# A change to a kernel

A Trainium2 kernel in raw Bass. Each change is traced through the code before it is run; then its result is given, and at the end why.

## The inputs

From the reference program:

~~~python
kernel_name = 'mk_metaformer_d1_conv_nhwc256_r2_9c6d52'
~~~

The reference program's inputs, by name, type and shape:

~~~text
x: float32 [1, 256, 64, 128]
L0_conv_protein_pair: float32 [1, 256, 256, 64]
L0_conv_compound_pair: float32 [1, 64, 64, 64]
L0_conv_z_mask: float32 [1, 256, 64, 1]
L0_conv_ln_w: float32 [128]
L0_conv_ln_b: float32 [128]
L0_conv_lnc_w: float32 [64]
L0_conv_lnc_b: float32 [64]
L0_conv_gate_w: float32 [128, 64]
L0_conv_gate_b: float32 [64]
L0_conv_lin_w: float32 [128, 64]
L0_conv_lin_b: float32 [64]
L0_conv_eg_w: float32 [128, 128]
L0_conv_eg_b: float32 [128]
L0_conv_as_w: float32 [64, 128]
L0_conv_as_b: float32 [128]
L0_ffn_Wr: float32 [128, 8]
L0_ffn_br: float32 [8]
L0_ffn_ln_g: float32 [8, 128]
L0_ffn_ln_b: float32 [8, 128]
L0_ffn_W1: float32 [8, 128, 512]
L0_ffn_b1: float32 [8, 512]
L0_ffn_W2: float32 [8, 512, 128]
L0_ffn_b2: float32 [8, 128]
~~~

## The kernel

This version passes the check below. Parts that the changes do not touch are left out, as marked.

~~~python
import numpy as np
import concourse.bass as bass
from concourse import mybir
from contextlib import ExitStack
f32 = mybir.dt.float32
bf16 = mybir.dt.bfloat16
ALU = mybir.AluOpType
ACT = mybir.ActivationFunctionType
AX = mybir.AxisListType
P = 128
NP, NC, E, C = 256, 64, 128, 64
IC = NP // P
TG = 4
GROUPS = IC * NC // TG
# ... lines 15 to 31 stand in the diff
BATCHES = ((0, 0, NC), (1, 0, SPLIT), (1, SPLIT, NC))
AHEAD = 7
BIG = 3.0e38
f16 = mybir.dt.float16
i32 = mybir.dt.int32
u32 = mybir.dt.uint32
def pipeline(eng, count, unroll, stages, depth=2, before=None, after=None):
    longest = max(max(lag) if isinstance(lag, tuple) else lag for lag, _ in stages)
    peel = -(-(longest + depth) // unroll)
    def step(n, u, top):
        for lag, stage in stages:
            if isinstance(lag, tuple):
                at_work = [not isinstance(n, int) or 0 <= n - l < top for l in lag]
                if any(at_work):
                    stage(n, u, at_work)
                continue
            if isinstance(n, int) and not 0 <= n - lag < top:
                continue
            stage(n - lag, (u - lag) % unroll)
    for n in range(peel * unroll):
        if before and n % unroll == 0:
            before(n)
        step(n, n % unroll, count)
    if after:
        assert after[0] >= count - 1
    with eng.Fori(peel, count // unroll) as t:
        if before:
            before(t * unroll)
        for u in range(unroll):
            step(t * unroll + u, u, count)
    if after and after[0] == count - 1:
        after[1]()
    for n in range(count, count + longest):
        if before and n % unroll == 0:
            before(n)
# ... lines 67 to 72 stand in the diff
            eng.wait_ge(sem, base)
# ... lines 74 to 80 stand in the diff
        def sem(name):
            return ctx.enter_context(nc.semaphore(name))
        PPb = sb("PPb", [P, P, IC * C])
# ... lines 84 to 88 left out
        rows = sb("rows", [P, NC, ROW])
        xr = rows[:, :, :].rearrange("p j r -> p (j r)")[:, 0:8 * TG * E].rearrange("p (s t e) -> p s t e", s=8, t=TG)
        work = sb("work", [P, 5632])
# ... lines 92 to 116 left out
        ones3 = sb("ones3", [3, P], bf16)
        ident = sb("ident", [P, P])
        K8 = sb("K8", [P, NE])
# ... lines 120 to 122 left out
        brow = ABTf[0:1, 1024:1408].bitcast(bf16).rearrange("p (r n) -> p r n", r=3)
        brow2 = ABTf[0:1, 1408:1792].bitcast(bf16).rearrange("p (r n) -> p r n", r=3)
# ... lines 125 to 162 stand in the diff
        W1s = flat[:, 8192:12288].rearrange("p (e h) -> p e h", e=NE)
        W2s = flat[:, 12288:16384].rearrange("p (e k d) -> p e k d", e=NE, k=HC)
        b1r = CPz[0:1, :, :].rearrange("p c j -> p (c j)")
# ... lines 166 to 190 stand in the diff
            "w_loaded v_setup p_setup t_setup b3_dma cp_loaded cp_done "
# ... lines 192 to 194 left out
            "x1T_psum x1T_copied x1_kept logit_psum logit_done "
# ... lines 196 to 202 stand in the diff
        g_loaded = [sem(f"g_loaded{u}") for u in range(4)]
        pp_loaded = [sem(f"pp_loaded{u}") for u in range(IC)]
# ... lines 205 to 212 stand in the diff
        block = ctx.enter_context(nc.Block())
        x3 = x.rearrange("o (p h) j e -> (o h) p j e", p=P)
        g4 = g_dram.rearrange("p (n q) -> p n q", n=GROUPS)
        NW = 17
        out_rows = out.rearrange("o i j e -> (o i j) e")
        @block.sync
        def _(sp):
# ... lines 220 to 235 left out
            def pp_piece(h, n):
                sp.dma_start(PPb[:, bass.ds(n * 8, 8), :], ppv[:, h, bass.ds(n * 8, 8), :]).then_inc(pp_loaded[h], 16)
            xg = x3.rearrange("h p (n t) e -> h p n (t e)", t=TG)
            cpv = cp.rearrange("o j k c -> k (o j) c")
            def load_x(n, u):
                wait_reuse(sp, s.x_norm, n, 8)
                wait_reuse(sp, s.x_norm2, n, 8)
                sp.dma_start(xr[:, u, :, :].rearrange("p t e -> p (t e)"),
                             xg[bass.ds(n // GH, 1), :, bass.ds(n % GH, 1), :].rearrange("h p n q -> p (h n q)")).then_inc(x_loaded[u], 16)
                if u % 2:
                    pp_piece(0, n // 2)
                if u % 4 == 0:
                    for q in range(2):
# ... lines 249 to 255 stand in the diff
                        sp.wait_ge(g_stored[v], 16 * (GROUPS // 4))
                else:
                    sp.wait_ge(s.tail_done, 1)
                sp.wait_ge(s.blk_done, 8 * (h + 1))
                def load_gates(n, u):
                    wait_reuse(sp, s.x1_kept, n, 4, GH * h)
                    wait_reuse(sp, s.x1T_psum, n, 4, GH * h)
                    sp.dma_start(gr[:, u, :, :].rearrange("p t e -> p (t e)"),
                                 g4[:, bass.ds(n + GH * h, 1), :].rearrange("p a q -> p (a q)")).then_inc(g_loaded[u], 16)
                    sp.dma_start(xk[:, u, :, :].rearrange("p t e -> p (t e)"),
                                 xg[h:h + 1, :, bass.ds(n, 1), :].rearrange("h p n q -> p (h n q)")).then_inc(g_loaded[u], 16)
# ... lines 267 to 270 left out
            sp.dma_start(W1s, W1.rearrange("e d h -> d e h")).then_inc(fw_loaded, 16)
            sp.dma_start(W2s, W2.rearrange("e (k p) d -> p e k d", p=P)).then_inc(fw_loaded, 16)
            sp.dma_start(b1r, b1.rearrange("(o e) d -> o (e d)", o=1)).then_inc(fw_loaded, 16)
# ... lines 274 to 311 stand in the diff
            pool.memset(meanw[:, :], 1.0 / P).then_inc(s.p_setup, 1)
            pool.memset(run[:, :], 0.0).then_inc(s.p_setup, 1)
            pool.wait_ge(s.p_setup, 11)
            pool.affine_select(out=ident[:, :], in_=ident[:, :], compare_op=ALU.not_equal, fill=1.0,
                               base=0, pattern=[[-1, P]], channel_multiplier=1).then_inc(s.p_setup, 1)
            pool.tensor_copy(K8[:, :], K8i).then_inc(s.p_setup, 1)
            pool.tensor_copy(IG[:, :], IGi[:, :]).then_inc(s.p_setup, 1)
            pool.tensor_copy(tau[:, :], taui[:, :]).then_inc(s.p_setup, 1)
            pool.affine_select(out=tri[:, :], in_=tri[:, :], compare_op=ALU.is_ge, fill=0.0,
                               base=-1, pattern=[[1, P]], channel_multiplier=-1).then_inc(s.p_setup, 1)
# ... lines 322 to 335 left out
            for h in range(IC):
# ... lines 337 to 362 left out
                else:
# ... lines 364 to 368 left out
                    for i in range(STEPS):
# ... lines 370 to 374 left out
                        if i >= GH:
# ... lines 376 to 405 stand in the diff
            for r in range(3):
                act.dma_start(zb3[r:r + 1, :], brow[:, r, :]).then_inc(s.b3_dma, 16)
                act.dma_start(ab3[r:r + 1, :], brow2[:, r, :]).then_inc(s.b3_dma, 16)
            def norm_x(n, u):
# ... lines 410 to 412 left out
                for t in (2, 3):
                    i = act.activation(zh[:, g, t, :], xr[:, u, t, :], ACT.Identity, bias=shift[:, w, g, t - 2:t - 1],
                                       scale=rs2[:, w, g * TG + t:g * TG + t + 1])
# ... lines 416 to 439 left out
            for h in range(IC):
# ... lines 441 to 475 left out
                def weights(b):
                    _, j0, j1 = BATCHES[b]
# ... lines 478 to 485 left out
                if h:
# ... lines 487 to 492 left out
                    act.activation(gbT, ps[7][:, 0:2 * NE], ACT.Copy).then_inc(s.gb_kept, 1)
                    act.wait_ge(s.gb_kept, 1)
                    for e in range(NE):
                        a = act.activation(Am[:, e, :], ident[:, :], ACT.Identity, bias=gbT[:, NE + e:NE + e + 1], scale=gbT[:, e:e + 1])
                    a.then_inc(s.am_done, 1)
                weights(2 * h)
# ... lines 499 to 516 stand in the diff
            dve.memset(asz[:, :, :], 0.0).then_inc(s.v_setup, 1)
# ... lines 518 to 526 left out
            dve.tensor_tensor(rowv[:, 3, 0:E], ps[1][0:1, 0:E], rowv[:, 1, 0:E], ALU.add).then_inc(s.v_setup, 1)
# ... lines 528 to 589 left out
            dve.wait_ge(s.p_setup, 16)
            dve.tensor_scalar(gbM[:, 0:NE], ident[0:2 * NE, 0:NE], SCALE, None, ALU.mult)
            dve.tensor_tensor(gbM[:, NE:], ident[0:2 * NE, NE:2 * NE], ident[0:2 * NE, 0:NE], ALU.subtract).then_inc(s.gbM_step, 1)
            dve.wait_ge(s.gbM_step, 1)
# ... lines 594 to 600 stand in the diff
            def choose(b):
                h, j0, j1 = BATCHES[b]
                nj, c = j1 - j0, choices[b]
                tails = [TAIL * b]
                def tail(i):
                    i.then_inc(s.tail, 1)
                    tails[0] += 1
                    dve.wait_ge(s.tail, tails[0])
                over = lambda a, shape: a.rearrange("p (t o) -> p t o", o=1).broadcast_to(shape)
# ... lines 610 to 617 left out
                for r in range(2):
# ... lines 619 to 622 left out
                    if r == 0:
                        tail(dve.tensor_tensor(c.oh, k8, bc(c.m12[:, S1, :]), ALU.is_equal))
                        tail(dve.scalar_tensor_tensor(L[:, j0:j1, :], c.oh, -BIG, L[:, j0:j1, :], ALU.mult, ALU.add))
                dve.tensor_tensor(c.m12[:, DL, :], c.m12[:, M2, :], c.m12[:, M1, :], ALU.subtract)
# ... lines 627 to 641 stand in the diff
                tail(dve.tensor_copy(tot[:, :], c.rank[:, :, nj - 1:nj].rearrange("p g o -> p (g o)")))
                dve.tensor_scalar(c.base, IG[:, :], float(CAP), -1.0, ALU.mult, ALU.add)
                sh, dv = (rows[:, j0:j1, q:q + 1].rearrange("p j o -> p (j o)") for q in (SH, RS))
                tail(dve.tensor_tensor(sh, sh, dv, ALU.mult))
                dve.tensor_tensor(c.base, c.base, run[:, :], ALU.add)
# ... lines 647 to 662 stand in the diff
                dve.tensor_scalar(rows[:, j0:j1, WLO:WHI + 1], rows[:, j0:j1, WLO:WHI + 1], 1.0 / SCALE, None, ALU.mult).then_inc(s.tail_done, 1)
            for h in range(IC):
                dve.wait_ge(s.blk_copied, 8 * h + 8)
                g0 = GH * h
# ... lines 667 to 702 left out
                def deviations(i, u, at_work):
# ... lines 704 to 707 left out
                    if at_work[1]:
                        at = bass.ds((i - X1LAG - 1) * TG, TG)
# ... lines 710 to 720 left out
                def gate_b(n, u4):
                    dve.wait_ge(s.as_done, n + (1 + g0))
# ... lines 723 to 725 left out
                    dve.wait_ge(s.as_mul, n + (1 + g0))
                    dve.tensor_tensor(gr[:, u4, :, :], gr[:, u4, :, :], xk[:, u4, :, :], ALU.add).then_inc(s.x1_done, 1)
# ... lines 728 to 731 left out
            def step(i):
# ... lines 733 to 770 stand in the diff
                i = dve.scalar_tensor_tensor(W2h[:, e, 1, :, :], W2s[:, e, :, :], SCALE, W2h[:, e, 0, :, :], ALU.mult, ALU.subtract)
# ... lines 772 to 776 left out
            for r in range(3):
                fstep(dve.tensor_copy(b2p[:, r, :], b2s))
# ... lines 779 to 812 stand in the diff
            pe.wait_ge(s.p_setup, 16)
# ... lines 814 to 832 left out
                i.then_inc(s.proj_done, 1)
# ... lines 834 to 842 stand in the diff
                        pe.wait_ge(s.blk_done, 8 * h)
# ... lines 844 to 873 left out
                g0 = GH * h
# ... lines 875 to 895 left out
                def logit(n, u):
                    pe.wait_ge(s.x1T_copied, n + (1 + g0))
                    wait_reuse(pe, s.logit_done, n, 1, g0)
# ... lines 899 to 906 left out
                    pe.wait_ge(s.gb_kept, 1)
# ... lines 908 to 915 stand in the diff
                if e >= 4:
                    pe.wait_ge(s.f_step, 2 + e - 4)
                pe.matmul(ps[e % 4][:, :], Am[:, e, :], W1s[:, e, :], start=True, stop=False)
                pe.matmul(ps[e % 4][:, :], mean16, b1r[:, e * H:(e + 1) * H], start=False, stop=True).then_inc(s.ft_setup, 1)
# ... lines 920 to 972 stand in the diff
    nc = bacc.Bacc("TRN2", target_bir_lowering=False, num_devices=1)
    arrays, args = {}, []
    for name in INS:
# ... lines 976 to 987 stand in the diff
    + ["L0_ffn_" + n for n in "Wr br ln_g ln_b W1 b1 W2 b2".split()]
~~~

## The check

Each version is built for the chip and then run in the instruction-level simulator with its race detector on. The run must end, and the outputs must be finite and agree with the reference within bounds. A version can fail by a data race, a semaphore race, a deadlock, NaN or inf, wrong values, a read of memory that it has not written, or a refusal by the build. The simulator fills memory that was never written with NaN and refuses most reads of bytes that still belong to an earlier tile. The race detector takes semaphore waits and drains, with what follows from them, as order. Queue order serves between TensorE's matmuls and transposes, except in the row-tile case below; on another engine it does not order a compute instruction's write after an earlier compute instruction's read, whatever the distance. It also counts as data races, when nothing orders them, two engines on one PSUM bank and 32-partition quadrant, reads included; two matmuls from different row tiles of one tiling mode into one bank and quadrant; and two Pool instructions in which different Q7 cores both read or both write the same 16 partitions, the cores being counted from each operand's start partition. A wait on an engine's compute instruction covers its earlier compute instructions. Most reads of SBUF or PSUM bytes last written under another tensor's name are refused, padding included.

## Change 1, to the kernel above

~~~diff
--- before.py
+++ after.py
@@ -15,17 +15,19 @@
 GH = GROUPS // IC
 NE, D, H = 8, 128, 512
 HC = H // P
-NPAIR = NE * (NE - 1) // 2
 N = NP * NC
-RB = 2
-TR = RB * P
-CAP = N + TR
-CT = CAP // TR
-RING = 4
-TILES = -(-((N + NPAIR * (TR - 1)) // TR) // RING) * RING
+LISTS = 2
+NG = LISTS * NE
+CAP = N + P
+CT = CAP // P
+HALVES = 2
+RING = 6
+CUT = -(-((N + (NE - 1) * (P - 1)) // P) // HALVES)
+TILES = LISTS * CUT
 SCALE = 16.0
 ROW = D + 8
-R1, RS, SH, WLO, WHI, TOK = range(D, D + 6)
+ROW2 = ROW + D
+R1, RS, SH, WLO, WHI, TOK, POS = range(D, D + 7)
 X1LAG = 4
 STEPS = GH + X1LAG
 SPLIT = 28
@@ -67,6 +69,30 @@
         step(n, n % unroll, count)
         if after and after[0] == n:
             after[1]()
+def two_lists(eng, stages, depth, before=None):
+    longest = max(lag for lag, _ in stages)
+    def step(n, u):
+        for lag, stage in stages:
+            if isinstance(n, int) and not 0 <= n - lag < TILES:
+                continue
+            stage(n - lag, (u - lag) % RING, int(n - lag >= CUT) if isinstance(n, int) else now[0])
+    def single(n0, n1):
+        for n in range(n0, n1):
+            if before and n % RING == 0:
+                before(n)
+            step(n, n % RING)
+    now = [0]
+    at = 0
+    for now[0], start, end in ((0, longest + depth, CUT), (1, CUT + longest, TILES)):
+        first, last = -(-start // RING), end // RING
+        single(at, first * RING)
+        with eng.Fori(first, last) as t:
+            if before:
+                before(t * RING)
+            for u in range(RING):
+                step(t * RING + u, u)
+        at = last * RING
+    single(at, TILES + longest)
 def wait_reuse(eng, sem, n, depth, base=0):
     if isinstance(n, int) and n < depth:
         if base:
@@ -74,7 +100,7 @@
         return
     eng.wait_ge(sem, n + (base - depth + 1))
 def build(nc, x, pp, cp, z_mask, ln_w, ln_b, lnc_w, lnc_b, gate_w, gate_b, lin_w, lin_b, eg_w, eg_b,
-          as_w, as_b, Wr, br, ffn_g, ffn_b, W1, b1, W2, b2, pairs, out, g_dram, row_dram):
+          as_w, as_b, Wr, br, ffn_g, ffn_b, W1, b1, W2, b2, out, g_dram, row_dram, row2_dram):
     with ExitStack() as ctx:
         def sb(name, shape, dt=f32):
             return ctx.enter_context(nc.sbuf_tensor(name, shape, dt))
@@ -125,38 +151,42 @@
         Wraw = ABTf[:, 1792:2048]
         xk = ABTf[:, 0:2048].rearrange("p (s t e) -> p s t e", s=4, t=TG)
         L = work[:, 3072:3584].rearrange("p (j e) -> p j e", e=NE)
-        M1, M2, S1, S2, DL, LT, PA, PB, PT, PID = range(10)
+        M1, M2, S1, S2, DL, LT, PA, PB, PT, PU = range(10)
         idx = sb("idx", [P, NC], u32)
-        tot = sb("tot", [P, NPAIR], bf16)
-        run = sb("run", [P, NPAIR])
-        IG = sb("IG", [P, NPAIR])
-        IGi = work[:, 5568:5568 + NPAIR].bitcast(i32)
-        pairT = sb("pairT", [P, 2, NPAIR])
+        tot = sb("tot", [P, NG], bf16)
+        run = sb("run", [P, NG])
+        IG = sb("IG", [P, NG])
+        IGi = work[:, 5568:5568 + NG].bitcast(i32)
         tri = sb("tri", [P, P], bf16)
         allone = sb("allone", [P, P], bf16)
         meanw = sb("meanw", [P, P])
-        pad = work[:, 1536:1536 + RB * ROW].rearrange("p (b r) -> p b r", b=RB)
+        pad = work[:, 2048:2048 + ROW2]
         tokid = sb("tokid", [P, IC, NC], i32)
-        tau = sb("tau", [P, 1])
-        taui = work[:, 5608:5609].bitcast(i32)
-        nti = work[:, 0:2 * NPAIR].bitcast(i32).rearrange("p (v g) -> p v g", v=2)
-        ntf = work[:, 64:64 + 8 * NPAIR].rearrange("p (v g) -> p v g", v=8)
-        Q = work[:, 320:328]
+        tau = sb("tau", [P, HALVES])
+        taui = work[:, 5608:5608 + HALVES].bitcast(i32)
+        nti = work[:, 0:2 * NG].bitcast(i32).rearrange("p (v g) -> p v g", v=2)
+        ntf = work[:, 64:64 + 3 * NG].rearrange("p (v g) -> p v g", v=3)
+        below = work[:, 128:128 + HALVES * NG].rearrange("p (b g) -> p b g", b=HALVES)
+        ends_below = work[:, 192:192 + HALVES * NG].rearrange("p (b g) -> p b g", b=HALVES)
+        NQ = HALVES * LISTS
+        group, passed, Q = work[:, 256:256 + NQ], work[:, 264:264 + NQ], work[:, 272:272 + 2 * NQ]
         gbM = sb("gbM", [2 * NE, 2 * NE])
-        TAIL, FSTEPS = 27, 15
-        first_row = work[0:1, 512:512 + P].bitcast(i32)
-        experts = work[0:1, 768:768 + 2 * P + 4].bitcast(i32).rearrange("p (n v) -> p n v", v=2)
+        TAIL, FSTEPS = 25, 15
+        first_row = work[0:1, 1024:1024 + HALVES * TILES].bitcast(i32).rearrange("p (n b) -> p n b", b=HALVES)
+        EFRONT = 3
+        EROWS = TILES + EFRONT + RING
+        experts = work[0:1, 1408:1408 + HALVES * EROWS].bitcast(i32).rearrange("p (n b) -> p n b", b=HALVES)
         class Choice:
             def __init__(self, space, nj, eqs, oh, rank, ohp, keep, m12, base):
                 def take(start, size):
                     return space[:, start:start + size]
                 self.eqs = take(eqs, NE * nj).rearrange("p (j e) -> p j e", e=NE)
                 self.oh = take(oh, NE * nj).rearrange("p (j e) -> p j e", e=NE)
-                self.rank = take(rank, NPAIR * nj).rearrange("p (g j) -> p g j", g=NPAIR)
-                self.ohp = take(ohp, NPAIR * nj // 2).bitcast(bf16).rearrange("p (g j) -> p g j", g=NPAIR)
-                self.keep = take(keep, NPAIR * nj // 2).bitcast(bf16).rearrange("p (g j) -> p g j", g=NPAIR)
+                self.rank = take(rank, NG * nj).rearrange("p (g j) -> p g j", g=NG)
+                self.ohp = take(ohp, NG * nj // 2).bitcast(bf16).rearrange("p (g j) -> p g j", g=NG)
+                self.keep = take(keep, NG * nj // 2).bitcast(bf16).rearrange("p (g j) -> p g j", g=NG)
                 self.m12 = take(m12, 10 * nj).rearrange("p (v j) -> p v j", v=10)
-                self.base = take(base, NPAIR)
+                self.base = take(base, NG)
         flat = PPb[:, :, :].rearrange("p a b -> p (a b)")
         W1h = flat[:, 0:4096].bitcast(f16).rearrange("p (e r h) -> p e r h", e=NE, r=2)
         W2h = flat[:, 4096:8192].bitcast(f16).rearrange("p (e r k d) -> p e r k d", e=NE, r=2, k=HC)
@@ -166,25 +196,22 @@
         ABf = AB[:, :, :, :].rearrange("p h c j -> p (h c j)")
         b2s = ABf[0:1, 0:NE * D]
         b2p = ABf[0:1, 1024:2560].bitcast(bf16).rearrange("p (r n) -> p r n", r=3)
-        b23 = ABf[0:3, 2560:3072].bitcast(bf16)
-        nk = NPAIR * SPLIT // 2
+        b23 = ABf[:, 2560:3072].bitcast(bf16)
+        nk = NG * SPLIT // 2
         at = 4480 + 2 * NE * SPLIT
         choices = [Choice(work, NC, 0, 512, 1024, 2816, 3712, 4608, 5376),
                    Choice(ABf, SPLIT, 4480, 4480 + NE * SPLIT, at, at + 2 * nk, at + 3 * nk, at + 4 * nk, at + 4 * nk + 10 * SPLIT),
                    Choice(work, NC - SPLIT, 0, 512, 1024, 2816, 3712, 4608, 5376)]
-        at += 4 * nk + 10 * SPLIT + NPAIR
-        choices[2].keep = ABf[:, at:at + NPAIR * (NC - SPLIT) // 2].bitcast(bf16).rearrange("p (g j) -> p g j", g=NPAIR)
+        at += 4 * nk + 10 * SPLIT + NG
+        choices[2].keep = ABf[:, at:at + NG * (NC - SPLIT) // 2].bitcast(bf16).rearrange("p (g j) -> p g j", g=NG)
         gbn = ABf[0:2 * NE, 3072:3200]
         gbT = ABf[:, 3200:3216]
         Am = ABf[:, 3328:4352].rearrange("p (e m) -> p e m", e=NE)
-        Hf = ABf[:, 0:2 * RB * H].rearrange("p (e q h) -> p e q h", e=2, q=2)
-        Hp = ABf[:, 4096:8192].bitcast(f16).rearrange("p (s r k t) -> p s r k t", s=4, r=2, k=HC)
+        Hf = ABf[:, 0:2 * H].rearrange("p (b h) -> p b h", b=HALVES)
+        Hp = ABf[:, 4608:6656].bitcast(f16).rearrange("p (s r h) -> p s r h", s=4, r=2)
         Bf = B[:, :, :].rearrange("p j c -> p (j c)")
-        Rw = Bf[:, 0:RING * RB * ROW].rearrange("p (s b r) -> p s b r", s=RING, b=RB)
-        xn = Bf[:, 1088:2112].rearrange("p (s b d) -> p s b d", s=RING, b=RB)
-        xTp = Bf[:, 2112:2624].bitcast(f16).rearrange("p (s r t) -> p s r t", s=2, r=2)
-        acc = Bf[:, 2624:3648].rearrange("p (s b d) -> p s b d", s=RING, b=RB)
-        token = Bf[:, 3648:3656].bitcast(u32).rearrange("p (s b) -> p s b", s=RING)
+        Rw = Bf[:, 0:RING * HALVES * ROW2].rearrange("p (s b r) -> p s b r", s=RING, b=HALVES)
+        xTp = Bf[:, 3200:3712].bitcast(f16).rearrange("p (s r t) -> p s r t", s=2, r=2)
         mean16 = ABf[0:1, 4352:4480]
         ps = [ctx.enter_context(nc.psum_tensor(f"ps{i}", [P, 512], f32)) for i in range(8)]
         S = {n: sem(n) for n in (
@@ -196,7 +223,7 @@
             "rs_kept tail w_given rank_psum keep_set tail_done "
             "table Q_done tbl_psum cnt_done tbl_done pads_out pad_set "
             "gbM_step f_step ft_setup gb_kept am_done w1_high w2_high b3f_dma "
-            "store_next token_kept xn_scaled xn_done xT_psum xT_hi xT_lo y_first y_done".split())}
+            "store_next b23_zero xn_done xT_psum xT_hi xT_lo".split())}
         s = type("S", (), S)
         x_loaded = [sem(f"x_loaded{u}") for u in range(8)]
         g_stored = [sem(f"g_stored{u}") for u in range(4)]
@@ -205,8 +232,8 @@
         moved = [sem(f"moved{u}") for u in range(4)]
         scattered = sem("scattered")
         fw_loaded = sem("fw_loaded")
-        h_psum, h_done = ([sem(f"{name}{q}") for q in range(4)] for name in ("h_psum", "h_done"))
-        h_high, h_parts, y_psum = ([sem(f"{name}{e}") for e in range(2)] for name in ("h_high", "h_parts", "y_psum"))
+        h_psum, h_full, h_parts, y_psum, y_done = ([sem(f"{name}{b}") for b in range(HALVES)]
+                                                   for name in ("h_psum", "h_full", "h_parts", "y_psum", "y_done"))
         r_loaded = [sem(f"r_loaded{u}") for u in range(RING)]
         o_stored = [sem(f"o_stored{u}") for u in range(RING)]
         HB = (2, 3, 6, 7)
@@ -249,7 +276,6 @@
                         sp.dma_start(CPraw[q * C:(q + 1) * C, bass.ds(n * 2, 8), :],
                                      cpv[:, bass.ds(n * 2, 8), :]).then_inc(s.cp_loaded, 16)
             pipeline(sp, GROUPS, 8, [(0, load_x)], depth=8)
-            sp.dma_start(pairT[:, :, :], pairs.rearrange("(o r) g -> o r g", o=1).broadcast_to([P, 2, NPAIR])).then_inc(s.cp_loaded, 16)
             for h in range(IC):
                 if h == 0:
                     for v in range(4):
@@ -274,38 +300,44 @@
             sp.dma_start(gbn[0:NE, :], ffn_g).then_inc(fw_loaded, 16)
             sp.dma_start(gbn[NE:, :], ffn_b).then_inc(fw_loaded, 16)
             sp.dma_start(b2s, b2.rearrange("(o e) d -> o (e d)", o=1)).then_inc(fw_loaded, 16)
-            sp.wait_ge(s.pad_set, 3)
-            sp.dma_start(row_dram[NPAIR * CAP:NPAIR * CAP + TR, :].rearrange("(p b) r -> p b r", b=RB), pad).then_inc(s.pads_out, 16)
+            sp.wait_ge(s.pad_set, 2)
+            sp.dma_start(row_dram[NE * CAP:NE * CAP + P, :], pad[:, 0:ROW]).then_inc(s.pads_out, 16)
+            sp.dma_start(row2_dram[NE * CAP:NE * CAP + P, :], pad).then_inc(s.pads_out, 16)
             sp.wait_ge(s.cnt_done, 1)
-            with sp.Fori(0, NPAIR // 4) as quad:
-                _, counts = nc.values_load_multi_w_load_instructions(nti[0:1, 1, bass.ds(quad * 4, 4)], [mybir.EngineType.SP],
-                                                                     min_val=0, max_val=N)
-                for k in range(4):
-                    sp.dma_start(row_dram[bass.ds((quad * 4 + k) * CAP + counts[k], TR), :].rearrange("(p b) r -> p b r", b=RB),
-                                 pad).then_inc(s.pads_out, 16)
+            for table, width, g0 in ((row_dram, ROW, 0), (row2_dram, ROW2, NE)):
+                for q in range(0, NE, 4):
+                    _, counts = nc.values_load_multi_w_load_instructions(nti[0:1, 1, g0 + q:g0 + q + 4], [mybir.EngineType.SP],
+                                                                         min_val=0, max_val=N)
+                    for k in range(4):
+                        sp.dma_start(table[bass.ds(counts[k] + (q + k) * CAP, P), :], pad[:, 0:width]).then_inc(s.pads_out, 16)
             sp.wait_ge(s.f_step, FSTEPS)
+            sp.wait_ge(s.b23_zero, 1)
             for r in range(3):
                 sp.dma_start(b23[r:r + 1, :], b2p[:, r, :]).then_inc(s.b3f_dma, 16)
             sp.wait_ge(s.tbl_done, 1)
             for u in range(4):
                 sp.wait_ge(moved[u], 16 * NC // 4)
             sp.wait_ge(scattered, 16 * NC)
-            sp.wait_ge(s.pads_out, 16 * (NPAIR + 1))
-            def load_tile(n, u):
+            sp.wait_ge(s.pads_out, 16 * (NG + 2))
+            def load_tile(n, u, second):
                 if not isinstance(n, int) or n >= RING:
-                    sp.wait_ge(s.y_done, n - (RING - 1))
-                first = sp.value_load(first_row[:, bass.ds(n, 1)], min_val=0, max_val=NPAIR * CT)
-                sp.dma_start(Rw[:, u, :, :].rearrange("p b r -> p (b r)"),
-                             row_dram[bass.ds(first * TR, TR), :].rearrange("(p b) r -> p (b r)", b=RB)).then_inc(r_loaded[u], 16)
-            pipeline(sp, TILES, RING, [(0, load_tile)], depth=RING)
+                    sp.wait_ge(o_stored[u], (n // RING) * (16 * HALVES))
+                if isinstance(n, int) and n == CUT:
+                    for v in range(RING):
+                        sp.wait_ge(o_stored[v], 16 * HALVES * len(range(v, CUT, RING)))
+                table, width = (row2_dram, ROW2) if second else (row_dram, ROW)
+                for b in range(HALVES):
+                    first = sp.value_load(first_row[:, bass.ds(n, 1), b], min_val=0, max_val=NE * CT)
+                    sp.dma_start(Rw[:, u, b, 0:width], table[bass.ds(first * P, P), :]).then_inc(r_loaded[u], 16)
+            two_lists(sp, [(0, load_tile)], RING)
         @block.gpsimd
         def _(pool):
             pool.memset(half[:, :], -0.5).then_inc(s.p_setup, 1)
             pool.memset(ident[:, :], 0.0).then_inc(s.p_setup, 1)
             pool.memset(ones3[:, :], 1.0).then_inc(s.p_setup, 1)
             pool.iota(K8i[:, :], pattern=[[-1, NE]], base=NE, channel_multiplier=0).then_inc(s.p_setup, 1)
-            pool.iota(IGi[:, :], pattern=[[1, NPAIR]], base=0, channel_multiplier=0).then_inc(s.p_setup, 1)
-            pool.iota(taui[:, :], pattern=[[0, 1]], base=0, channel_multiplier=1).then_inc(s.p_setup, 1)
+            pool.iota(IGi[:, :], pattern=[[0, LISTS], [1, NE]], base=0, channel_multiplier=0).then_inc(s.p_setup, 1)
+            pool.iota(taui[:, :], pattern=[[1, HALVES]], base=0, channel_multiplier=HALVES).then_inc(s.p_setup, 1)
             pool.iota(tokid[:, :, :], pattern=[[NC, IC], [1, NC]], base=0, channel_multiplier=IC * NC).then_inc(s.p_setup, 1)
             pool.memset(tri[:, :], 1.0).then_inc(s.p_setup, 1)
             pool.memset(allone[:, :], 1.0).then_inc(s.p_setup, 1)
@@ -376,30 +408,24 @@
                             scatter(TG * (i - GH), TG * (i - GH + 1))
                     scatter(TG * X1LAG, SPLIT)
                     pool.wait_ge(s.tail_done, 3)
-                    pool.memset(pad[:, :, 0:TOK], 0.0).then_inc(s.pad_set, 1)
-                    pool.memset(pad[:, :, TOK + 1:], 0.0).then_inc(s.pad_set, 1)
-                    pool.memset(pad[:, :, TOK:TOK + 1].bitcast(i32), 1 << 20).then_inc(s.pad_set, 1)
+                    pool.memset(pad[:, :], 0.0).then_inc(s.pad_set, 1)
+                    pool.wait_ge(s.pad_set, 1)
+                    pool.memset(pad[:, TOK:POS + 1].bitcast(i32), 1 << 20).then_inc(s.pad_set, 1)
                     scatter(SPLIT, NC)
             last_token = pool.to_reg(N - 1)
-            def norm_tile(n, u):
-                pool.wait_ge(r_loaded[u], (n // RING) * 16 + 16)
-                wait_reuse(pool, s.xT_psum, n, RING)
-                pool.tensor_tensor(xn[:, u, :, :], Rw[:, u, :, 0:D], Rw[:, u, :, RS:RS + 1].broadcast_to([P, RB, D]), ALU.mult).then_inc(s.xn_scaled, 1)
-                if not isinstance(n, int) or n >= RING:
-                    pool.wait_ge(o_stored[u], (n // RING) * 16 * RB)
-                pool.wait_ge(s.xn_scaled, n + 1)
-                pool.tensor_tensor(xn[:, u, :, :], xn[:, u, :, :], Rw[:, u, :, SH:SH + 1].broadcast_to([P, RB, D]), ALU.add).then_inc(s.xn_done, 1)
-                pool.tensor_copy(token[:, u, :], Rw[:, u, :, TOK:TOK + 1].rearrange("p b o -> p (b o)").bitcast(u32)).then_inc(s.token_kept, 1)
-            def store_tile(n, u):
-                pool.wait_ge(s.token_kept, n + 1)
-                pool.wait_ge(s.y_done, n + 1)
-                pool.sem_inc(s.store_next, 1)
-                for b in range(RB):
-                    pool.indirect_dma_start(out_rows, bass.IndirectOffsetOnAxis(ap=token[:, u, b:b + 1], axis=0),
-                                            acc[:, u, b, :], None, bounds_check=last_token, oob_is_err=False).then_inc(o_stored[u], 16)
-            pipeline(pool, TILES, RING, [(0, norm_tile), (3, store_tile)], depth=RING)
+            last_row = pool.to_reg(NE * CAP - 1)
+            def store_tile(n, u, second):
+                for b in range(HALVES):
+                    pool.wait_ge(y_done[b], n + 1)
+                    pool.sem_inc(s.store_next, 1)
+                    at = TOK if second else POS
+                    pool.indirect_dma_start(out_rows if second else row2_dram,
+                                            bass.IndirectOffsetOnAxis(ap=Rw[:, u, b, at:at + 1].bitcast(u32), axis=0),
+                                            Rw[:, u, b, 0:D] if second else Rw[:, u, b, :], None,
+                                            bounds_check=last_token if second else last_row, oob_is_err=False).then_inc(o_stored[u], 16)
+            two_lists(pool, [(3, store_tile)], 1)
             for u in range(RING):
-                pool.wait_ge(o_stored[u], 16 * RB * (TILES // RING))
+                pool.wait_ge(o_stored[u], 16 * HALVES * len(range(u, TILES, RING)))
         @block.scalar
         def _(act):
             act.wait_ge(s.v_setup, 12)
@@ -499,18 +525,21 @@
             for e in range(NE):
                 act.wait_ge(s.ft_setup, e + 2)
                 act.activation(W1h[:, e, 0, :], ps[e % 4][:, :], ACT.Copy).then_inc(s.w1_high, 1)
-            def xT_high(n, u):
+            def xT_high(n, u, second):
                 act.wait_ge(s.xT_psum, n + 1)
                 if not isinstance(n, int) or n >= 2:
-                    act.wait_ge(h_psum[3], n - 1)
-                act.activation(xTp[:, u % 2, 0, :], ps[u % 2][:, 0:TR], ACT.Copy).then_inc(s.xT_hi, 1)
-            def gelus(n, u, e):
-                for q in range(2):
-                    act.wait_ge(h_psum[2 * e + q], n + 1)
-                    if not isinstance(n, int) or n >= 1:
-                        act.wait_ge(h_parts[e], n)
-                    act.activation(Hf[:, e, q, :], ps[HB[2 * e + q]][:, :], ACT.Gelu, scale=1.0 / SCALE).then_inc(h_done[2 * e + q], 1)
-            pipeline(act, TILES, RING, [(0, xT_high), (1, lambda n, u: gelus(n, u, 0)), (1, lambda n, u: gelus(n, u, 1))])
+                    act.wait_ge(h_psum[1], n - 1)
+                act.activation(xTp[:, u % 2, 0, :], ps[u % 2][:, 0:HALVES * P], ACT.Copy).then_inc(s.xT_hi, 1)
+            def gelus(n, u, b):
+                hs = 2 * (u % 2) + b
+                act.wait_ge(h_psum[b], n + 1)
+                if not isinstance(n, int) or n >= 2:
+                    act.wait_ge(y_psum[b], n - 1)
+                act.activation(Hp[:, hs, 0, :], ps[HB[hs]][:, :], ACT.Gelu, scale=1.0 / SCALE)
+                if not isinstance(n, int) or n >= 1:
+                    act.wait_ge(h_parts[b], n)
+                act.activation(Hf[:, b, :], ps[HB[hs]][:, :], ACT.Gelu, scale=1.0 / SCALE).then_inc(h_full[b], 1)
+            two_lists(act, [(1, xT_high), (2, lambda n, u, second: gelus(n, u, 0)), (2, lambda n, u, second: gelus(n, u, 1))], 2)
         @block.vector
         def _(dve):
             dve.memset(CPz[:, :, :], 0.0).then_inc(s.v_setup, 1)
@@ -594,7 +623,7 @@
             dve.tensor_scalar(gbM[:, NE:], gbM[:, NE:], SCALE / D, None, ALU.mult).then_inc(s.gbM_step, 1)
             pipeline(dve, GROUPS // 2, 4, [(0, stat_x), (1, norm_x), (3, lambda q, v: ab_x(q * 2 + 1, 1)),
                                               (1, lambda q, v: norm_group(q, v, 1)), (2, lambda q, v: ab_x(q * 2, 0))])
-            dve.wait_ge(s.cp_loaded, 16 * (2 * GROUPS // 4 + 1))
+            dve.wait_ge(s.cp_loaded, 16 * (2 * GROUPS // 4))
             for q in range(2):
                 lo, hi = q * C, (q + 1) * C
                 dve.tensor_copy(CPz[lo:hi, q::2, :], CPraw[lo:hi, :, q::2].rearrange("k j c -> k c j")).then_inc(s.cp_done, 1)
@@ -627,15 +656,14 @@
                 dve.tensor_tensor(c.m12[:, PA, :], c.m12[:, S1, :], c.m12[:, S2, :], ALU.max)
                 dve.tensor_tensor(c.m12[:, PB, :], c.m12[:, S1, :], c.m12[:, S2, :], ALU.min)
                 tail(dve.tensor_tensor(c.m12[:, LT, :], c.m12[:, S1, :], c.m12[:, S2, :], ALU.is_gt))
-                dve.tensor_scalar(c.m12[:, PT, :], c.m12[:, PA, :], -0.5, 1.5, ALU.mult, ALU.add)
                 tail(dve.tensor_scalar(c.m12[:, LT, :], c.m12[:, LT, :], -2.0, 1.0, ALU.mult, ALU.add))
-                dve.tensor_tensor(c.m12[:, PT, :], c.m12[:, PT, :], c.m12[:, PA, :], ALU.mult)
                 tail(dve.tensor_tensor(c.m12[:, DL, :], c.m12[:, DL, :], c.m12[:, LT, :], ALU.mult))
-                tail(dve.tensor_tensor(c.m12[:, PID, :], c.m12[:, PT, :], c.m12[:, PB, :], ALU.subtract))
-                tail(dve.tensor_scalar(c.m12[:, PID, :], c.m12[:, PID, :], float(NPAIR - 1), None, ALU.add))
-                gj = [P, NPAIR, nj]
-                tail(dve.tensor_tensor(c.ohp, c.m12[:, PID, :].rearrange("p (o j) -> p o j", o=1).broadcast_to(gj),
-                                       over(IG[:, :], gj), ALU.is_equal))
+                gj = [P, NG, nj]
+                ej = [P, NE, nj]
+                for r in range(LISTS):
+                    i = dve.tensor_tensor(c.ohp[:, r * NE:(r + 1) * NE, :], c.m12[:, PA + r, :].rearrange("p (o j) -> p o j", o=1).broadcast_to(ej),
+                                          over(K8[:, :], ej), ALU.is_equal)
+                tail(i)
                 dve.wait_ge(s.keep_set, 2 * b + 2)
                 fl = lambda a: a.rearrange("p g j -> p (g j)")
                 tail(dve.tensor_tensor_scan(fl(c.rank), fl(c.keep), fl(c.ohp), 0.0, ALU.mult, ALU.add))
@@ -647,16 +675,17 @@
                 tail(dve.tensor_scalar(sh, sh, -1.0, 1.0, ALU.mult, ALU.add))
                 dve.wait_ge(s.rank_psum, b + 1)
                 if h == 0:
-                    dve.memset(rows[:, :, TOK + 1:], 0.0)
+                    dve.memset(rows[:, :, POS + 1:], 0.0)
                 dve.tensor_copy(rows[:, j0:j1, TOK:TOK + 1].rearrange("p j o -> p (j o)").bitcast(i32), tokid[:, h, j0:j1])
-                dve.tensor_tensor(run[:, :], run[:, :], ps[7][:, 64:64 + NPAIR], ALU.add)
-                tail(dve.tensor_tensor(c.base, c.base, ps[7][:, 0:NPAIR], ALU.add))
+                dve.tensor_tensor(run[:, :], run[:, :], ps[7][:, 64:64 + NG], ALU.add)
+                tail(dve.tensor_tensor(c.base, c.base, ps[7][:, 0:NG], ALU.add))
                 tail(dve.tensor_tensor(c.rank, c.rank, over(c.base, gj), ALU.add))
                 tail(dve.tensor_tensor(c.rank, c.rank, c.ohp, ALU.mult))
-                tail(dve.tensor_reduce(c.m12[:, PT, :], c.rank.rearrange("p g j -> p j g"), AX.X, ALU.add))
+                tail(dve.tensor_reduce(c.m12[:, PT:PT + LISTS, :], c.rank.rearrange("p (l g) j -> p l j g", l=LISTS), AX.X, ALU.add))
                 if h:
                     for u in range(4):
                         dve.wait_ge(moved[u], 16 * NC // 4)
+                dve.tensor_copy(rows[:, j0:j1, POS:POS + 1].rearrange("p j o -> p (j o)").bitcast(i32), c.m12[:, PU, :])
                 tail(dve.tensor_copy(idx[:, j0:j1], c.m12[:, PT, :]))
                 assert tails[0] == TAIL * (b + 1), tails
                 dve.wait_ge(s.w_given, b + 1)
@@ -733,38 +762,41 @@
                 i.then_inc(s.table, 1)
                 steps[0] += 1
                 dve.wait_ge(s.table, steps[0])
-            NT_, ENDS, ONES, CMP, TMP, OHG, T2 = range(7)
+            NT_, ENDS, ONES = range(3)
             dve.tensor_copy(nti[:, 1, :], run[:, :]).then_inc(s.cnt_done, 1)
             dve.memset(ntf[:, ONES, :], 1.0)
-            step(dve.tensor_scalar(ntf[:, NT_, :], run[:, :], float(TR - 1), None, ALU.add))
+            step(dve.tensor_scalar(ntf[:, NT_, :], run[:, :], float(P - 1), None, ALU.add))
+            dve.memset(ntf[:, ONES, NE:NE + 1], 0.0)
             step(dve.tensor_copy(nti[:, 0, :], ntf[:, NT_, :]))
-            step(dve.tensor_scalar(nti[:, 0, :], nti[:, 0, :], TR.bit_length() - 1, None, ALU.arith_shift_right))
+            step(dve.tensor_scalar(nti[:, 0, :], nti[:, 0, :], P.bit_length() - 1, None, ALU.arith_shift_right))
             step(dve.tensor_copy(ntf[:, NT_, :], nti[:, 0, :]))
             step(dve.tensor_tensor_scan(ntf[:, ENDS, :], ntf[:, ONES, :], ntf[:, NT_, :], 0.0, ALU.mult, ALU.add))
-            q = lambda k: Q[:, k:k + 1]
-            step(dve.tensor_scalar(ntf[:, CMP, :], ntf[:, ENDS, :], tau[:, :], None, ALU.is_le))
-            step(dve.tensor_tensor(ntf[:, TMP, :], ntf[:, CMP, :], ntf[:, ENDS, :], ALU.mult))
-            dve.tensor_reduce(q(3), ntf[:, CMP, :], AX.X, ALU.add)
-            step(dve.tensor_reduce(q(4), ntf[:, TMP, :], AX.X, ALU.max))
-            dve.tensor_scalar(ntf[:, OHG, :], IG[:, :], q(3), None, ALU.is_equal)
-            step(dve.tensor_scalar(q(0), q(3), float(CT), None, ALU.mult))
-            dve.tensor_tensor(ntf[:, TMP, :], ntf[:, OHG, :], pairT[:, 0, :], ALU.mult)
-            dve.tensor_tensor(ntf[:, T2, :], ntf[:, OHG, :], pairT[:, 1, :], ALU.mult)
-            step(dve.tensor_tensor(q(0), q(0), tau[:, :], ALU.add))
-            dve.tensor_reduce(q(1), ntf[:, TMP, :], AX.X, ALU.add)
-            dve.tensor_reduce(q(2), ntf[:, T2, :], AX.X, ALU.add)
-            step(dve.tensor_tensor(q(0), q(0), q(4), ALU.subtract))
-            step(dve.tensor_scalar(q(0), q(0), float(NPAIR * CT), None, ALU.min))
+            bg = [P, HALVES, NG]
+            ends = ntf[:, ENDS, :].rearrange("p (o g) -> p o g", o=1).broadcast_to(bg)
+            bl = lambda a: a.rearrange("p (b l) -> p b l", b=HALVES)
+            taus = tau[:, :].rearrange("p (b o) -> p b o", o=1).broadcast_to([P, HALVES, LISTS])
+            step(dve.tensor_tensor(below, ends, tau[:, :].rearrange("p (b o) -> p b o", o=1).broadcast_to(bg), ALU.is_le))
+            step(dve.tensor_tensor(ends_below, below, ends, ALU.mult))
+            dve.tensor_reduce(group, below.rearrange("p b (l g) -> p (b l) g", l=LISTS), AX.X, ALU.add)
+            step(dve.tensor_reduce(passed, ends_below.rearrange("p b (l g) -> p (b l) g", l=LISTS), AX.X, ALU.max))
+            dve.tensor_scalar(Q[:, NQ:], group, float(NE - 1), None, ALU.min)
+            dve.tensor_tensor(bl(passed), taus, bl(passed), ALU.subtract)
+            step(dve.tensor_scalar(Q[:, 0:NQ], group, float(CT), None, ALU.mult))
+            step(dve.tensor_tensor(Q[:, 0:NQ], Q[:, 0:NQ], passed, ALU.add))
+            step(dve.tensor_scalar(Q[:, 0:NQ], Q[:, 0:NQ], float(NE * CT), None, ALU.min))
             dve.sem_inc(s.Q_done, 1)
+            dve.memset(experts[:, :, :], 0)
             dve.wait_ge(s.tbl_psum, 1)
-            dve.memset(experts[:, 0:2, :], 0)
-            dve.tensor_copy(first_row, ps[6][0:1, 0:P])
-            dve.tensor_copy(experts[:, 2:, :], ps[6][0:1, P:3 * P].rearrange("p (v n) -> p n v", v=2)).then_inc(s.tbl_done, 1)
+            for v, (table, at) in enumerate(((first_row, 0), (experts, EFRONT))):
+                i = dve.tensor_copy(table[:, at:at + TILES, :].rearrange("p (l t) b -> p l t b", l=LISTS),
+                                    ps[6 + v][0:1, :].rearrange("p (b l t) -> p l t b", b=HALVES, l=LISTS)[:, :, 0:CUT, :])
+            i.then_inc(s.tbl_done, 1)
             fs = [0]
             def fstep(i):
                 i.then_inc(s.f_step, 1)
                 fs[0] += 1
                 dve.wait_ge(s.f_step, fs[0])
+            dve.memset(ABf[:, 2560:3072], 0.0).then_inc(s.b23_zero, 1)
             dve.wait_ge(fw_loaded, 16 * 6)
             dve.wait_ge(s.w2_high, 1)
             for e in range(NE):
@@ -779,34 +811,27 @@
                 if r < 2:
                     fstep(dve.tensor_tensor(b2s, b2s, b2p[:, r, :], ALU.subtract))
             assert fs[0] == FSTEPS, fs
-            def xT_low(n, u):
+            def norm(n, u, second):
+                if second:
+                    return
+                dve.wait_ge(r_loaded[u], (n // RING) * (16 * HALVES) + 16 * HALVES)
+                for b in range(HALVES):
+                    i = dve.tensor_scalar(Rw[:, u, b, ROW:ROW2], Rw[:, u, b, 0:D], Rw[:, u, b, RS:RS + 1], Rw[:, u, b, SH:SH + 1], ALU.mult, ALU.add)
+                i.then_inc(s.xn_done, 1)
+            def xT_low(n, u, second):
                 dve.wait_ge(s.xT_hi, n + 1)
-                dve.tensor_tensor(xTp[:, u % 2, 1, :], ps[u % 2][:, 0:TR], xTp[:, u % 2, 0, :], ALU.subtract).then_inc(s.xT_lo, 1)
-            def split(n, u, e):
-                hs = (2 * u + e) % 4
-                high, low = (Hp[:, hs, r, :, :].rearrange("p k t -> p (k t)") for r in range(2))
-                full = Hf[:, e, :, :].rearrange("p q h -> p (q h)")
-                dve.wait_ge(h_done[2 * e + 1], n + 1)
-                if not isinstance(n, int) or n >= 2:
-                    dve.wait_ge(y_psum[e], n - 1)
-                dve.tensor_copy(high, full).then_inc(h_high[e], 1)
-                dve.wait_ge(h_high[e], n + 1)
-                dve.tensor_tensor(low, full, high, ALU.subtract).then_inc(h_parts[e], 1)
-            def mix(n, u, e):
-                dve.wait_ge(y_psum[e], n + 1)
-                if e == 0:
-                    if not isinstance(n, int) or n >= RING:
-                        dve.wait_ge(o_stored[u], (n // RING) * 16 * RB)
-                else:
-                    dve.wait_ge(s.y_first, n + 1)
-                for b in range(RB):
-                    i = dve.scalar_tensor_tensor(acc[:, u, b, :], ps[4 + e][:, b * D:(b + 1) * D], Rw[:, u, b, WLO + e:WLO + e + 1],
-                                                 Rw[:, u, b, 0:D] if e == 0 else acc[:, u, b, :], ALU.mult, ALU.add)
-                i.then_inc(s.y_done if e else s.y_first, 1)
-            def part(f, e):
-                return lambda n, u: f(n, u, e)
-            pipeline(dve, TILES, RING, [(0, xT_low), (1, part(split, 0)), (2, part(mix, 0)),
-                                     (1, part(split, 1)), (2, part(mix, 1))], depth=4)
+                dve.tensor_tensor(xTp[:, u % 2, 1, :], ps[u % 2][:, 0:HALVES * P], xTp[:, u % 2, 0, :], ALU.subtract).then_inc(s.xT_lo, 1)
+            def h_low(n, u, b):
+                hs = 2 * (u % 2) + b
+                dve.wait_ge(h_full[b], n + 1)
+                dve.tensor_tensor(Hp[:, hs, 1, :], Hf[:, b, :], Hp[:, hs, 0, :], ALU.subtract).then_inc(h_parts[b], 1)
+            def mix(n, u, second, b):
+                dve.wait_ge(y_psum[b], n + 1)
+                w = WHI if second else WLO
+                dve.scalar_tensor_tensor(Rw[:, u, b, 0:D], ps[4 + b][:, 0:D], Rw[:, u, b, w:w + 1], Rw[:, u, b, 0:D],
+                                         ALU.mult, ALU.add).then_inc(y_done[b], 1)
+            two_lists(dve, [(0, norm), (1, xT_low), (2, lambda n, u, second: h_low(n, u, 0)), (3, lambda n, u, second: mix(n, u, second, 0)),
+                            (2, lambda n, u, second: h_low(n, u, 1)), (3, lambda n, u, second: mix(n, u, second, 1))], 2)
         @block.tensor
         def _(pe):
             pe.wait_ge(s.w_loaded, 16 * NW)
@@ -834,9 +859,9 @@
             pipeline(pe, GROUPS, 4, [(0, zT_x), (1, proj)])
             pe.wait_ge(s.abm_done, GROUPS)
             def ranks(b):
-                pe.wait_ge(s.tail, TAIL * b + 20)
-                pe.matmul(ps[7][:, 0:NPAIR], tri[:, :], tot[:, :], start=True, stop=True)
-                pe.matmul(ps[7][:, 64:64 + NPAIR], allone[:, :], tot[:, :], start=True, stop=True).then_inc(s.rank_psum, 1)
+                pe.wait_ge(s.tail, TAIL * b + 18)
+                pe.matmul(ps[7][:, 0:NG], tri[:, :], tot[:, :], start=True, stop=True)
+                pe.matmul(ps[7][:, 64:64 + NG], allone[:, :], tot[:, :], start=True, stop=True).then_inc(s.rank_psum, 1)
             for h in range(IC):
                 for m in range(C // 2 // 4):
                     if h:
@@ -908,8 +933,8 @@
                 if h:
                     ranks(2)
             pe.wait_ge(s.Q_done, 1)
-            for k in range(3):
-                i = pe.matmul(ps[6][0:1, k * P:(k + 1) * P], Q[:, k:k + 1], ident[:, :], start=True, stop=True)
+            for k in range(2 * NQ):
+                i = pe.matmul(ps[6 + k // NQ][0:1, k % NQ * P:(k % NQ + 1) * P], Q[:, k:k + 1], ident[:, :], start=True, stop=True)
             i.then_inc(s.tbl_psum, 1)
             pe.wait_ge(s.am_done, 1)
             for e in range(NE):
@@ -920,53 +945,54 @@
             pe.wait_ge(s.f_step, FSTEPS)
             pe.wait_ge(s.b3f_dma, 48)
             pe.wait_ge(s.tbl_done, 1)
-            def xT(n, u):
-                pe.wait_ge(s.xn_done, n + 1)
-                wait_reuse(pe, s.xT_lo, n, 2)
-                for b in range(RB):
-                    i = pe.transpose(ps[u % 2][:, b * P:(b + 1) * P], xn[:, u, b, :], ident[:, :])
+            def xT(n, u, second):
+                if second:
+                    pe.wait_ge(r_loaded[u], (n // RING) * (16 * HALVES) + 16 * HALVES)
+                else:
+                    pe.wait_ge(s.xn_done, n + 1)
+                if not isinstance(n, int) or n >= 2:
+                    pe.wait_ge(s.xT_lo, n - 1)
+                for b in range(HALVES):
+                    i = pe.transpose(ps[u % 2][:, b * P:(b + 1) * P], Rw[:, u, b, ROW:ROW2], ident[:, :])
                 i.then_inc(s.xT_psum, 1)
             chosen = []
             def load_experts(n):
                 _, chosen[:] = nc.values_load_multi_w_load_instructions(
-                    experts[:, bass.ds(n, RING + 2), :].rearrange("p n v -> p (n v)"), [mybir.EngineType.PE],
+                    experts[:, bass.ds(n, RING + 1), :].rearrange("p n b -> p (n b)"), [mybir.EngineType.PE],
                     min_val=0, max_val=NE - 1,
-                    skip_runtime_bounds_check_because="each is an expert of the pairs' table, or the zero before them")
-            def up(n, u, e):
-                x_ = chosen[((u + 1) % RING + 1) * 2 + e]
+                    skip_runtime_bounds_check_because="each is an expert of the table, or the zero beside them")
+            def up(n, u, b):
+                hs = 2 * (u % 2) + b
+                x_ = chosen[((u + 2) % RING + 1) * HALVES + b]
                 pe.wait_ge(s.xT_lo, n + 1)
+                if not isinstance(n, int) or n >= 2:
+                    pe.wait_ge(h_full[b], n - 1)
                 w = lambda r, k: W1h[:, bass.ds(x_, 1), r, k * P:(k + 1) * P].rearrange("p a m -> p (a m)")
+                xt = lambda r: xTp[:, u % 2, r, b * P:(b + 1) * P]
                 for k in range(HC):
-                    q = 2 * e + k // 2
-                    if k % 2 == 0 and (not isinstance(n, int) or n >= 1):
-                        pe.wait_ge(h_done[q], n)
-                    o = ps[HB[q]][:, k % 2 * TR:(k % 2 + 1) * TR]
-                    pe.matmul(o, w(0, k), xTp[:, u % 2, 0, :], start=True, stop=False)
-                    pe.matmul(o, w(0, k), xTp[:, u % 2, 1, :], start=False, stop=False)
-                    i = pe.matmul(o, w(1, k), xTp[:, u % 2, 0, :], start=False, stop=True)
-                    if k % 2:
-                        i.then_inc(h_psum[q], 1)
-            def down(n, u, e):
-                hs = (2 * u + e) % 4
-                x_ = chosen[(u + 2) % RING * 2 + e]
-                pe.wait_ge(h_parts[e], n + 1)
+                    o = ps[HB[hs]][:, k * P:(k + 1) * P]
+                    pe.matmul(o, w(0, k), xt(0), start=True, stop=False)
+                    pe.matmul(o, w(0, k), xt(1), start=False, stop=False)
+                    i = pe.matmul(o, w(1, k), xt(0), start=False, stop=True)
+                i.then_inc(h_psum[b], 1)
+            def down(n, u, b):
+                hs = 2 * (u % 2) + b
+                x_ = chosen[(u + 3) % RING * HALVES + b]
+                pe.wait_ge(h_parts[b], n + 1)
                 if not isinstance(n, int) or n >= 1:
-                    pe.wait_ge(s.y_first if e == 0 else s.y_done, n)
-                o = lambda b: ps[4 + e][:, b * D:(b + 1) * D]
+                    pe.wait_ge(y_done[b], n)
+                o = ps[4 + b][:, 0:D]
                 w = lambda r, k: W2h[:, bass.ds(x_, 1), r, k, :].rearrange("p a d -> p (a d)")
-                hk = lambda r, k, b: Hp[:, hs, r, k, b * P:(b + 1) * P]
-                pe.matmul(ps[4 + e][:, 0:RB * D], ones3[:, :],
-                          b23[:, bass.ds(x_ * D, D)].rearrange("p (b d) -> p b d", b=1).broadcast_to([3, RB, D]), start=True, stop=False)
+                hk = lambda r, k: Hp[:, hs, r, k * P:(k + 1) * P]
+                pe.matmul(o, allone[:, :], b23[:, bass.ds(x_ * D, D)], start=True, stop=False)
                 for k in range(HC):
-                    for b in range(RB):
-                        pe.matmul(o(b), hk(0, k, b), w(0, k), start=False, stop=False)
-                        pe.matmul(o(b), hk(1, k, b), w(0, k), start=False, stop=False)
-                    for b in range(RB):
-                        i = pe.matmul(o(b), hk(0, k, b), w(1, k), start=False, stop=(k == HC - 1 and b == RB - 1))
-                i.then_inc(y_psum[e], 1)
-            def part(f, e):
-                return lambda n, u: f(n, u, e)
-            pipeline(pe, TILES, RING, [(0, xT), (1, part(up, 0)), (2, part(down, 0)), (1, part(up, 1)), (2, part(down, 1))], before=load_experts)
+                    pe.matmul(o, hk(0, k), w(0, k), start=False, stop=False)
+                    pe.matmul(o, hk(1, k), w(0, k), start=False, stop=False)
+                    i = pe.matmul(o, hk(0, k), w(1, k), start=False, stop=(k == HC - 1))
+                i.then_inc(y_psum[b], 1)
+            def part(f, b):
+                return lambda n, u, second: f(n, u, b)
+            two_lists(pe, [(1, xT), (2, part(up, 0)), (3, part(down, 0)), (2, part(up, 1)), (3, part(down, 1))], 2, before=load_experts)
 def kernel(**inputs):
     import concourse.bacc as bacc
     from concourse.bass_utils import run_bass_kernel_spmd as run
@@ -976,12 +1002,11 @@
         a = np.ascontiguousarray(inputs[name])
         arrays["in_" + name] = a
         args.append(nc.dram_tensor("in_" + name, a.shape, f32, kind="ExternalInput").ap())
-    arrays["pairs"] = np.array([(a, b) for a in range(NE) for b in range(a + 1, NE)], np.float32).T.copy()
-    args.append(nc.dram_tensor("pairs", (2, NPAIR), f32, kind="ExternalInput").ap())
     out = nc.dram_tensor("out", (1, NP, NC, E), f32, kind="ExternalOutput").ap()
     g_dram = nc.dram_tensor("g_dram", (P, IC * NC * E), f32, kind="Internal").ap()
-    row_dram = nc.dram_tensor("row_dram", (NPAIR * CAP + TR, ROW), f32, kind="Internal").ap()
-    build(nc, *args, out, g_dram, row_dram)
+    row_dram = nc.dram_tensor("row_dram", (NE * CAP + P, ROW), f32, kind="Internal").ap()
+    row2_dram = nc.dram_tensor("row2_dram", (NE * CAP + P, ROW2), f32, kind="Internal").ap()
+    build(nc, *args, out, g_dram, row_dram, row2_dram)
     r = run(nc, [arrays], core_ids=[0])
     return r.results[0]["out"]
 INS = ["x"] + ["L0_conv_" + n for n in "protein_pair compound_pair z_mask ln_w ln_b lnc_w lnc_b gate_w gate_b lin_w lin_b eg_w eg_b as_w as_b".split()] \
~~~

### Trace

1. The diff in order.
 - Constants: `NPAIR`, `RB`, `TR` go. `NG`=16, `CAP`=16384+128=16512, `CT`=129, `RING`=6, `CUT`, `TILES`=2·`CUT`, `ROW2`=264, `POS`=D+6.
 - `two_lists`: a new driver, used by SP, Pool, ACT, DVE and PE in the expert phase.
 - `build`: `pairs` goes and `row2_dram` comes.
 - Views of `work`, `ABf` and `Bf`: pad, tables, `Choice`, `Hf`, `Hp`, `Rw`, `xTp`, `b23`.
 - Semaphores: `b23_zero`, `h_full[b]`, `y_done[b]`; others drop.
 - SP: pads into two tables, and `load_tile` with an extra wait at `n == CUT`.
 - Pool: iotas, pad, `store_tile`. ACT: `xT_high`, `gelus`.
 - DVE: choice tails, table, `norm`, `xT_low`, `h_low`, `mix`.
 - PE: `ranks` threshold, table matmuls into ps[6] and ps[7], `xT`, `up`, `down`.
 - `kernel`: the argument list.

2. Constants. (16384 + 7·127)//128 = 17273//128 = 134, so `CUT` = 67 and `TILES` = 134. Could a list need 135 blocks? The lower expert is one of 0..6 and the higher one of 1..7, so seven groups pad by at most 889 rows, and 128 + 6 = 134 blocks is the maximum. That fits 67 tiles of two.

3. The choice tails. Old tails removed: the two on `PID`; 27 − 2 = 25, and `ranks` moves 20 → 18. `PA` and `PB` are written before `tail(... LT ...is_gt)`, whose wait covers them before `ohp` reads them. `K8` holds 8−e, so PA (the larger score) selects the lower expert, in list 0. The reduce writes PT and PU, and a tail follows before `POS` and `idx` read them. Closed.

4. Views. `rank` ends at 1024+16·64 = 2048; pad is 2048..2312; `first_row` 1024..1292; `experts` 1408..1694 (EROWS = 143). `Rw` takes 6·2·264 = 3168, below `xTp` at 3200. `Hp` is 4608..6656, clear of `mean16` at 4352..4480. No overlap among the live ones.

5. The table. `ntf[:, ONES, NE]` = 0 restarts the scan at the second list. The two memsets on ONES are followed by `step`s, which wait on a later instruction. An exhausted list gives min(…, 8·129 = 1032), the pad block at row 132096 = NE·CAP. Columns k of ps[6] and ps[7] are (b l) blocks of 128, matching the rearrange `p (b l t) -> p l t b`. PE waits `Q_done`; DVE waits `tbl_psum`; PE waits `tbl_done` before `up` reuses ps[6] and ps[7]. In order.

6. Is all of `b23` written before its K=128 matmul? `dve.memset(ABf[:, 2560:3072], 0.0).then_inc(s.b23_zero, 1)`, then SP waits `b23_zero` before the three row DMAs and PE waits `b3f_dma` at 48. Rows 3..127 are zero. Closed.

7. `two_lists` trips. SP (longest 0, depth 6): singles 0..5, loop t=1..10 giving n=6..65, singles 66..71, loop t=12..21 giving 72..131, singles 132 and 133. PE (longest 3, depth 2): start 5, first 1, last 11, so loop n=6..65; start 70, first 12; singles 66..71 again. In the loops, `second` is right: n−lag ≤ 65 in the first, ≥ 72−3 = 69 in the second. `step` skips a stage only outside 0..133; nothing drains the stages between the lists, so step 68 on PE runs tile 67 at lag 1 ahead of tile 66 at lag 2.

8. Ring reuse, ordinary trips. n=6, u=0: SP waits `o_stored[0]` ≥ 32; tile 0's two stores give 32. Middle, n=36: waits 192 = tiles 0,6,..,30, six stores of 32. Each `r_loaded[u]` gains 32 per tile, and `norm` waits (n//6)·32+32. PE at step 7 runs `xT(6)`, which waits `xn_done` ≥ 7, then load 6, then store of tile 0; tile 0's `down` was at PE step 3. Progress is possible.

9. The changeover. SP at n=67 is a plain int, so it meets
 `sp.wait_ge(o_stored[v], 16 * HALVES * len(range(v, CUT, RING)))`.
 For v=0, range(0,67,6) has 12 entries, the last being tile 66: the wait is ≥ 384, reached only when tile 66 has been stored. This is needed because list 2 reads the rows of `row2_dram` that list 1 scatters. Who must advance for tile 66 to be stored?
 - Pool `store_tile(66)` waits `y_done[b]` ≥ 67.
 - DVE `mix(66)` waits `y_psum[b]` ≥ 67.
 - PE `down(66)`, lag 3, is issued at PE step 69.

10. PE's queue up to step 69. The stage order is `(1, xT), (2, up0), (3, down0), (2, up1), (3, down1)`. At step 68 the first stage is `xT(67)`, with second = int(67 >= 67) = 1, so it executes
 `pe.wait_ge(r_loaded[u], (n // RING) * (16 * HALVES) + 16 * HALVES)` with u=1: 11·32+32 = 384. Can earlier loads supply that? Slot 1 has held tiles 1,7,..,61: eleven tiles, 352. The missing 32 come only from tile 67's two DMAs, which stand behind SP's wait of step 9.

11. The cycle: SP before load 67 waits for the store of tile 66; that waits for `down(66)`; PE reaches `down(66)`, and even `up(66)`, only after the wait in `xT(67)`; that waits for load 67. Could PE pass over it? The Trainium skill's tensor engine page says only LDWEIGHTS is pulled ahead while matmuls stay in program order, and the wait itself sits in PE's instruction stream. Could another engine supply `r_loaded[1]`? Only `load_tile` increments it. Could `y_done` come otherwise? Only `mix` increments it. The counts are fixed, independent of data and timing.

12. Remaining places. `h_low` waits `h_full`, which follows both Gelu writes on ACT, so `Hp` high is covered. `mix` writes `Rw` before `y_done` releases the store. `norm` in list 1 writes the `ROW:ROW2` part of a slot after its reload. Symbolic `n // RING` with 6 rests on the builder's expressions; no printed line decides it.

13. Weighing: the placement, counts and table hold up. The cycle at tile 67 is certain on every schedule, and no earlier printed line fails. The forecast is that the first list runs up to about tile 66 and then SP and PE wait on each other for ever.

Verdict before the run: it deadlocks (chance of passing: 3 in 100).

### Result

The version failed with a data race.

~~~text
RaceCondition: Single-core race (core 0)
WRITE(work) without proper synchronization with prior op WRITE(work) which is DVE instruction #1340, but this WRITE is only synchronized with DVE instructions through #1339.
Prior Instruction I-7185 : DVE Memset out=[dt.int32@work_set+1408:[[5632, 1], [1, 286]]] mode=Const constant=0 
Current Instruction I-7188 : DVE TensorCopy out=[dt.int32@work_set+1414:[[5632, 1], [1, 268]]] in=[dt.float32@ps7_set:[[512, 1], [128, 2], [1, 67], [256, 2]]]  update:S[tbl_done]++1
~~~

## Trying a fix

The memset of `experts` is DVE instruction #1340: 286 integers from column 1408. The copy, 268 integers from 1414 (EFRONT 3 times HALVES 2), writes inside them. Between stands only `dve.wait_ge(s.tbl_psum, 1)`. PE raises `tbl_psum` after `Q_done`, which DVE gives before the memset, so that wait covers DVE through #1339. The change widened the memset over the copied columns; trace step 5 missed the two writes. A completion wait is needed: ahead of the last table `step`, its wait supplies one. `ntf[:, ONES]` already has one. The race stopped the run before tile 67, where trace steps 9 to 11 hold: PE, ACT and DVE enter tile 67 before finishing tile 66. `two_lists` has to finish the first list's stages first.

~~~diff
--- before.py
+++ after.py
@@ -72,14 +72,19 @@
 def two_lists(eng, stages, depth, before=None):
     longest = max(lag for lag, _ in stages)
-    def step(n, u):
+    def step(n, u, second):
         for lag, stage in stages:
             if isinstance(n, int) and not 0 <= n - lag < TILES:
                 continue
-            stage(n - lag, (u - lag) % RING, int(n - lag >= CUT) if isinstance(n, int) else now[0])
+            if isinstance(n, int) and int(n - lag >= CUT) != second:
+                continue
+            stage(n - lag, (u - lag) % RING, second)
     def single(n0, n1):
         for n in range(n0, n1):
             if before and n % RING == 0:
                 before(n)
-            step(n, n % RING)
+            if n == CUT:
+                for k in range(CUT, CUT + longest):
+                    step(k, k % RING, 0)
+            step(n, n % RING, int(n >= CUT))
     now = [0]
     at = 0
@@ -91,5 +96,5 @@
                 before(t * RING)
             for u in range(RING):
-                step(t * RING + u, u)
+                step(t * RING + u, u, now[0])
         at = last * RING
     single(at, TILES + longest)
@@ -784,7 +789,7 @@
             step(dve.tensor_scalar(Q[:, 0:NQ], group, float(CT), None, ALU.mult))
             step(dve.tensor_tensor(Q[:, 0:NQ], Q[:, 0:NQ], passed, ALU.add))
+            dve.memset(experts[:, :, :], 0)
             step(dve.tensor_scalar(Q[:, 0:NQ], Q[:, 0:NQ], float(NE * CT), None, ALU.min))
             dve.sem_inc(s.Q_done, 1)
-            dve.memset(experts[:, :, :], 0)
             dve.wait_ge(s.tbl_psum, 1)
             for v, (table, at) in enumerate(((first_row, 0), (experts, EFRONT))):
~~~

The table step's wait covers the memset, and its count stays unchanged. At 67 each engine first issues the first list's steps 67 to 69, then starts the second list, so tile 66 is stored without load 67. Steps 66 to 71 share one `load_experts` window, so draining keeps the right experts; every tile still runs once. The symbolic `n // RING` and an unseen hazard in the expert phase remain risks, but counts and reuse waits agree: passing is likely. Chance of passing: 79 in 100.

The patched version passed the check.

The patched version passed, though not run on a chip. The moved memset answers the reported race and the two hunks in `two_lists` answer the deadlock, but neither repair was run alone. Moving the memset puts it ahead of `Q_done`, slightly more order than needed. "Between stands only" the wait is false: the `first_row` copy stands there too. "Each engine first issues ... steps 67 to 69" is false: SP drains none, ACT 67 and 68.

## Why change 1 failed

The message's rule decides the race: on VectorE, overwriting words that the same engine wrote needs a wait or a drain that covers the earlier write. The kernel before the change zeroed `experts[:, 0:2, :]` and copied into `experts[:, 2:, :]`, disjoint words that needed none.

For the deadlock the rule is that a wait in an engine's stream holds everything issued behind it, so that engine's own work needed to meet the wait has to be issued first. Before the change `pipeline` ran one list, and no load waited for the stores of every earlier tile.

Whether the race would do harm on a chip is unclear. The Trainium skill's VectorE page measures stale same-engine reads after writes, removed by one intervening DVE op (the `first_row` copy stands between here); that is a read after a write, and this is a write after a write.

The trace in hindsight. Step 5 went wrong. It followed `Q_done`, `tbl_psum` and `tbl_done` between engines and closed with "In order", never setting `dve.memset(experts[:, :, :], 0)` against the copy into the same rows. The printed order, `sem_inc` first and memset after, shows that the `tbl_psum` wait does not reach the memset. The diff itself showed a disjoint `0:2` memset growing to the whole table. Step 4 compared views with one another, and this fault lies inside one view. Step 13's claims that the table holds up and that "no earlier printed line fails" fall with step 5, and so does its forecast that the first list runs to about tile 66: the reported fault is in the table, before any tile is loaded.

The deadlock of steps 9 to 11 recounts correctly, but it was not run, since the race came first. In the patched version `single` issues what is left of the first list at `n == CUT`, so `down(66)` comes before `xT(67)`; that the version ran to its end fits this.

To carry over. When a write on VectorE is added, widened or moved, compare its word range with each later access on that engine. Where they overlap, check that a drain stands between them, or a wait that follows from an increment carried by that write or by a later compute instruction of that engine, not from one placed before it. When a load is made to wait for the stores of all earlier tiles, check that every engine issues its work for those tiles before it waits for anything that follows from that load.
